# Two-layer transformer with mixture-of-experts and 4-bit quantised feed-forward, pipelined over sequences

A Trainium2 kernel in raw Bass, and a series of changes to it. Each change is traced through the code, then its result is given.

The kernel pushes B sequences through a software pipeline: body i works on layer-0 attention for sequence i, the expert feed-forward for i - 1, layer-1 attention for i - 2 and i - 3, and the quantised feed-forward for i - 3 and i - 4. PE does the matmuls and transposes into PSUM, ACT evaluates table functions and copies PSUM out, DVE combines and reduces, Pool normalises and masks, and SP moves rows by DMA. The PSUM buffers `SC`, `OT`, `MA` and `MB` are shared by several stages inside one body. Most hand-overs in the bodies are semaphore waits whose threshold comes from `count(n, per, k)`, which is n * per + k, clamped to between 0 and B * per when n is an int. Each engine runs its own in-order program, so correctness rests on those thresholds and on the engines issuing their steps in compatible orders.

## The inputs

The reference program's inputs, by name, type and shape:

~~~text
L0_attn_x: float32 [32, 256, 128]
L0_attn_W_qkv: float32 [16, 128, 24]
L0_attn_b_qkv: float32 [16, 24]
L0_attn_W_proj: float32 [128, 128]
L0_attn_b_proj: float32 [128]
L0_ffn_Wg: float32 [8, 128, 128]
L0_ffn_Wu: float32 [8, 128, 128]
L0_ffn_Wd: float32 [8, 128, 128]
L0_ffn_Wr: float32 [128, 8]
L0_ffn_temperature: float32 [1]
L1_attn_Wq: float32 [128, 128]
L1_attn_Wk: float32 [128, 128]
L1_attn_Wv: float32 [128, 128]
L1_attn_Wo: float32 [128, 128]
L1_attn_alibi_slopes: float32 [16]
L1_attn_power: float32 [1]
L1_ffn_w_gate: float32 [352, 128]
L1_ffn_w_up: float32 [352, 128]
L1_ffn_w_down: float32 [128, 352]
~~~

## The kernel

This version passes the check below. Parts that the changes do not touch are left out, as marked.

~~~python
import itertools
from contextlib import ExitStack
import numpy as np
import concourse.bass as bass
from concourse import mybir
FP32 = mybir.dt.float32
BF16 = mybir.dt.bfloat16
INT32 = mybir.dt.int32
ALU = mybir.AluOpType
ACT = mybir.ActivationFunctionType
AX = mybir.AxisListType
P = 128
T = 256
D = 128
TT = T // P
H, DH = 16, 8
PAIRS = H // 2
BLK = P + T
E, HID = 8, 128
FH = 352
FP = 88
FC = [128, 128, 96]
QB = 16
LN_EPS = 1e-5
PROB_EPS = 1e-6
NEG = -1e30
TERMS = [(0, 0), (0, 1), (1, 0), (1, 1), (0, 2), (2, 0)]
QK_ROWS = len(TERMS) * DH
K_ROWS = 96
VW = 32
CENTER = float(1.0 / np.e)
LOWER = float(0.5 - np.log(4.0 / 3.0))
UPPER = 0.5
ROUND = 1.5 * 2.0 ** 22
A1_SCALE = 16.0 / DH ** 0.5
G_MASKED = float((np.float32(-10000.0) / np.float32(10001.0) + np.float32(1.0)) * np.float32(0.5))
LEAD, LAG = 2, 4
RING0, RING1, RRING = 4, 4, 2
GH = P // VW
GROUPS = H // GH
HEADS_AT = ((0, 0), (1, 1), (1, 1), (1, 1), (1, 1), (1, 1), (1, 2), (2, 1))
QUANT_FIRST = 4
GATE_UP_AT = ((3, 0), (3, 1), (4, 0), (4, 1))
ROUTE_AT = ((5, 0), (5, 1), (7, 1))
HIDDEN_AT = ((6, 0), (6, 1), (7, 0))
class Steps:
    def __init__(self, eng, sem, per_seq, n):
        self.eng, self.sem, self.per_seq, self.n, self.k = eng, sem, per_seq, n, 0
    def mark(self, ins):
        ins.then_inc(self.sem, 1)
        self.k += 1
    def wait(self):
        self.eng.wait_ge(self.sem, self.n * self.per_seq + self.k)
    def close(self):
        assert self.k == self.per_seq, (self.sem, self.k, self.per_seq)
def build(nc, B, x, wq0, wk0, wv0, bq0, bk0, bv0, wo0, bo0, wg, wu, wd, wr, temp,
          wq1, wk1, wv1, wo1, slopes, power, fg, fu, fd, out):
    ctx = ExitStack()
    with ctx:
        def sb(name, shape, dt=FP32):
            return ctx.enter_context(nc.sbuf_tensor(name, shape, dt))
        def ps(name, shape, dt=FP32):
            return ctx.enter_context(nc.psum_tensor(name, shape, dt))
        def sem(name):
            return ctx.enter_context(nc.semaphore(name))
        WQ = {"a0": sb("wq0_sb", [P, D]), "a1": sb("wq1_sb", [P, D])}
        WK = {"a0": sb("wk0_sb", [P, D]), "a1": sb("wk1_sb", [P, D])}
        WV = {"a0": sb("wv0_sb", [P, D]), "a1": sb("wv1_sb", [P, D])}
        WO = {"a0": sb("wo0_sb", [P, D]), "a1": sb("wo1_sb", [P, D])}
# ... lines 70 to 93 left out
        PAIR_COLS = 2 * BLK
# ... lines 95 to 98 left out
        X = [sb("x_in", [P, TT, D]), sb("x_a0", [P, TT, D]), sb("x_f0", [P, TT, D]), sb("x_a1", [P, TT, D])]
# ... lines 100 to 126 left out
        PT = {"a0": pair[0:RING0], "a1": pair[RING0:RING0 + RING1]}
# ... lines 128 to 154 left out
        SC = [ps("sc0", [P, 2, 512]), ps("sc1", [P, 2, 512])]
        OT = ps("ot", [P, 2, 512])
        MA = ps("mm_a", [P, 512])
        MB = ps("mm_b", [P, 512])
        MM = {"a0": MA, "a1": MB}
# ... lines 160 to 221 left out
        def active(n):
            return not isinstance(n, int) or 0 <= n < B
        def count(n, per=1, k=None):
            k = per if k is None else k
            return max(0, min(n * per + k, B * per)) if isinstance(n, int) else n * per + k
# ... lines 227 to 235 left out
        def settle(eng):
            eng.sem_inc(settled, 1)
# ... lines 238 to 242 left out
        N_LOADS = len(loads) + 2
        @block.sync
        def _(sp):
            def load_x(n):
                sp.wait_ge(xh_ready[0], count(n - 1))
                settle(sp)
                sp.wait_ge(xb_ready, count(n - 1))
                settle(sp)
                sp.dma_start(X[0][:], x[n].rearrange("(t p) d -> p t d", p=P)).then_inc(x_loaded, 16)
            load_x(0)
            for dst, src in loads:
                sp.dma_start(dst[:], src).then_inc(w_loaded, 16)
            for i, src in enumerate((fg, fu)):
                sp.dma_start(fgu[:, i, :, :], src.rearrange("(c p) k -> p c k", p=FP)).then_inc(w_loaded, 16)
            sp.wait_ge(const_ready, 1)
            sp.dma_start(KS["a0"][QK_ROWS:QK_ROWS + 3], ones3[:]).then_inc(setup_rows, 16)
            sp.wait_ge(setup_dve, 1)
            for i in range(3):
                r = QK_ROWS + i
                sp.dma_start(QS["a1"][r:r + 1], rows[:, i]).then_inc(setup_rows, 16)
                sp.dma_start(QS["a1"][r + 3:r + 4], rows[:, 4]).then_inc(setup_rows, 16)
                sp.dma_start(KS["a1"][r:r + 1], rows[:, 3]).then_inc(setup_rows, 16)
                sp.dma_start(KS["a1"][r + 3:r + 4], rows[:, i]).then_inc(setup_rows, 16)
            sp.dma_start(QS["a1"][QK_ROWS + 6:QK_ROWS + 7], ones3[0:1]).then_inc(setup_rows, 16)
            sp.dma_start(KS["a1"][QK_ROWS + 6:QK_ROWS + 7],
                         half_row[:, None, :].to_broadcast([1, H, T])).then_inc(setup_rows, 16)
            def stack(a, n):
                sp.wait_ge(at[a, "parts_ready"], count(n))
                settle(sp)
                sp.wait_ge(at[a, "scored"], count(n - 1, PAIRS))
                settle(sp)
                for t, (i, j) in enumerate(TERMS):
                    r = t * DH
                    sp.dma_start(QS[a][r:r + DH], qkp[a][:, i, 0:T]).then_inc(at[a, "rows_landed"], 16)
                    sp.dma_start(KS[a][r:r + DH], qkp[a][:, j, T:2 * T]).then_inc(at[a, "rows_landed"], 16)
                if a == "a0":
                    sp.dma_start(QS[a][QK_ROWS:QK_ROWS + 3], QS["a1"][K_ROWS - 3:K_ROWS]).then_inc(at[a, "rows_landed"], 16)
            def stack_max(n):
                sp.wait_ge(s_mT, count(n))
                settle(sp)
                sp.dma_start(QS["a0"][QK_ROWS:QK_ROWS + 3], mT[:]).then_inc(s_m_landed, 16)
            def store(n):
                sp.wait_ge(f1_y, count(n))
                settle(sp)
                sp.dma_start(out[n].rearrange("(t p) d -> p t d", p=P), y[:]).then_inc(stored, 16)
            def body(i):
                nx, a0, f0, a1, t1, f1 = i + 1, i, i - 1, i - 2, i - 3, i - 4
                if active(a1):
                    stack("a1", a1)
                if active(nx):
                    stack("a0", nx)
                if active(i + 2) and not (isinstance(i, int) and i + 2 == 0):
                    load_x(i + 2)
                if active(nx):
                    stack_max(nx)
                if active(f1):
                    store(f1)
            run_bodies(sp, body)
            sp.wait_ge(stored, 16 * B)
        @block.tensor
        def _(pe):
            mm, turn = nc.tensor.matmul, nc.tensor.transpose
            pe.wait_ge(const_ready, 1)
            k = 0
            pe.wait_ge(setup_dve, 2)
            for g in range(2):
                turns = [turn(MM[("a0", "a1")[g]][:, c * FP:(c + 1) * FP], fgu[:, g, c, :], ident[0:FP, 0:FP])
                         for c in range(4)]
                turns[-1].then_inc(setup_T, 1)
            for c, w in enumerate(FC):
                last = turn(OT[0:w, 0, c * P:(c + 1) * P], fdn[:, c * P:c * P + w], ident[:])
            last.then_inc(setup_T, 1)
            pe.wait_ge(w_loaded, 16 * N_LOADS)
            pe.wait_ge(setup_rows, 16 * 15)
            pe.wait_ge(setup_done, 1)
            def turn_x(i, n, bank):
                pe.wait_ge(xh_ready[i], count(n))
                for t in range(TT):
                    last = turn(bank[:, t * P:(t + 1) * P], xh[i][:, t, :], ident[:])
                last.then_inc(xh_turned[i], 1)
            def make_qk(a, n):
                i = 0 if a == "a0" else 2
                bank = MM[a]
                pe.wait_ge(xT_ready[i], count(n))
                mm(bank[:, 0:P], WQ[a][:], xT[i][:, P:T], start=True, stop=True)
                mm(bank[:, P:T], WQ[a][:], xT[i][:, 0:P], start=True, stop=True)
                mm(bank[:, T:2 * T], WK[a][:], xT[i][:], start=True, stop=True).then_inc(at[a, "qk_made"], 1)
            def make_v(a, n):
                i = 0 if a == "a0" else 2
                pe.wait_ge(at[a, "qk_copied"], count(n, 4))
                if a == "a0":
                    pe.wait_ge(x_ready[1], count(n - 1))
                for t in range(TT):
                    last = mm(MB[:, t * D:(t + 1) * D], xT[i][:, t * P:(t + 1) * P], WV[a][:], start=True, stop=True)
                last.then_inc(at[a, "v_made"], 1)
            def max_scores(n, h):
                q, k, o = QS["a0"], KS["a0"], MA
                if h == 0:
                    pe.wait_ge(at["a0", "rows_landed"], 16 * count(n, 13))
                    pe.wait_ge(at["a0", "qk_copied"], count(n, 4))
                else:
                    pe.wait_ge(s_max_read, count(n, H, h))
                diag = o[:, 0:2 * T].rearrange("p (b k) -> p b k", k=T)[:, :, 0:P]
                mm(diag, identb[:], causal[:, None, :].to_broadcast([P, 2, P]), start=True, stop=False,
                   skip_group_check=True)
                mm(o[:, 0:P], q[:, h, P:T], k[:, h, 0:P], start=False, stop=False, skip_group_check=True)
                last = mm(o[:, P:BLK], q[:, h, 0:P], k[:, h, :], start=False, stop=True, skip_group_check=True)
                last.then_inc(s_max_scored, 1)
            def turn_max(n):
# ... lines 352 to 356 left out
                last.then_inc(s_m_turned, 1)
            def scores(a, n, p, slot):
                q, k = QS[a], KS[a]
                for j in range(2):
                    h, o = 2 * p + j, SC[slot][:, j]
                    mm(o[:, 0:T], k[:, h, 0:P], q[:, h, :], start=True, stop=True)
                    last = mm(o[:, T:BLK], k[:, h, P:T], q[:, h, 0:P], start=True, stop=True)
                last.then_inc(at[a, "scored"], 1)
            def scores0(n, p):
                if p == 0:
                    pe.wait_ge(s_m_landed, 16 * count(n))
                    pe.wait_ge(s_silu, count(n - 1, 2))
                else:
                    pe.wait_ge(at["a0", "p_exp"], count(n, PAIRS, p))
                scores("a0", n, p, 1)
            def scores1(n, p):
                if p == 0:
                    pe.wait_ge(at["a1", "rows_landed"], 16 * count(n, 12))
                    pe.wait_ge(x_ready[2], count(n + 1, 2))
                elif p == 1:
                    pe.wait_ge(at["a0", "p_exp"], count(n + 2, PAIRS))
                else:
                    pe.wait_ge(s_g, count(n, PAIRS, p - 1))
                scores("a1", n, p, p % 2)
            def values(a, n, g):
                if g == 0:
                    pe.wait_ge(at[a, "v_ready"], count(n))
                    pe.wait_ge(at[("a1", "on_ready") if a == "a0" else ("a0", "on_ready")], count(n - 3 if a == "a0" else n + 2))
                pe.wait_ge(at[a, "p_ready"], count(n, PAIRS, 2 * g + 2))
                for t in range(TT):
                    for j in range(GH):
                        h = GH * g + j
                        pt, c = PT[a][(h // 2) % len(PT[a])], VW * j
                        o = OT[c:c + VW, g // 2, (g % 2) * T:(g % 2 + 1) * T]
                        cols, src = (T, pt[:, h % 2, 0:T]) if t == 0 else (P, pt[:, h % 2, T:BLK])
                        last = mm(o[:, 0:cols], V[a][:, t, h, :], src, start=t == 0, stop=t == 1,
                                  tile_position=(0, c))
                last.then_inc(at[a, "p_used"], 1)
# ... lines 395 to 410 left out
            def project(a, n):
                pe.wait_ge(at[a, "onT_ready"], count(n))
                for t in range(TT):
                    last = mm(MB[:, t * D:(t + 1) * D], onT[a][:, t * P:(t + 1) * P], WO[a][:], start=True, stop=True)
                last.then_inc(at[a, "projected"], 1)
            def route(n):
                pe.wait_ge(xT_ready[1], count(n))
                for t in range(TT):
                    last = mm(MB[:, t * E:(t + 1) * E], xT[1][:, t * P:(t + 1) * P], Wr[:], start=True, stop=True)
                last.then_inc(s_routed, 1)
            def gates(n, half):
                pe.wait_ge(s_g, count(n - 2, PAIRS, PAIRS - 1 + half))
                for e in range(4 * half, 4 * half + 4):
                    o = SC[half][:, (e // 2) % 2, (e % 2) * T:(e % 2 + 1) * T]
                    last = mm(o, Wg[:, e, :], xT[1][:], start=True, stop=True)
                last.then_inc(s_gate, 1)
            def ups(n, u):
                if u < 2:
                    pe.wait_ge(s_silu, count(n, 2, 1))
                else:
                    pe.wait_ge(s_h, count(n, 4, u - 1))
                for e in (2 * u, 2 * u + 1):
                    last = mm(SC[0][:, u % 2, (e % 2) * T:(e % 2 + 1) * T], Wu[:, e, :], xT[1][:], start=True, stop=True)
                last.then_inc(s_up, 1)
            def downs(n, u):
                t, half = u // 2, u % 2
                if u < 2:
                    pe.wait_ge(s_h, count(n, 4, 3 + u))
# ... lines 439 to 444 left out
            def f1_gate_up(n, k):
# ... lines 446 to 448 left out
                else:
                    pe.wait_ge(f1_copied, count(n, 4, k))
                mm(MB[:, 0:FH], xT[3][:, t * P:(t + 1) * P], WguT[:, g, :], start=True, stop=True).then_inc(f1_up, 1)
            def f1_turn(n, t):
                if t == 0:
# ... lines 454 to 461 left out
            def f1_project(n):
# ... lines 463 to 467 left out
                last.then_inc(f1_down, 1)
            def between(i, p, j):
                nx, a0, t1, f1 = i + 1, i, i - 3, i - 4
                if active(a0):
                    if (p, j) == (0, 0):
                        turn_normalised("a0", a0)
                    if (p, j) == (0, 1):
                        project("a0", a0)
                    if (p, j) == ROUTE_AT[0]:
                        pe.wait_ge(at["a0", "v_ready"], count(nx))
                        pe.wait_ge(f1_copied, count(t1, 4))
                        turn_x(1, a0, MB)
                    if (p, j) == ROUTE_AT[1]:
                        route(a0)
                if active(nx) and (p, j) == (1, 1):
                    make_v("a0", nx)
                if active(t1):
                    if (p, j) == (2, 1):
                        pe.wait_ge(at["a0", "v_ready"], count(nx))
                        pe.wait_ge(x_ready[1], count(a0))
                        pe.wait_ge(x_ready[3], count(t1))
                        turn_x(3, t1, MB)
                    if (p, j) in GATE_UP_AT:
                        f1_gate_up(t1, GATE_UP_AT.index((p, j)))
                if active(f1):
                    if (p, j) in HIDDEN_AT[:2]:
                        f1_turn(f1, HIDDEN_AT.index((p, j)))
                    if (p, j) == HIDDEN_AT[2]:
                        f1_project(f1)
            def body(i):
# ... lines 498 to 505 left out
                for p in range(PAIRS + 2):
                    if active(a0) and p < PAIRS:
                        scores0(a0, p)
                    if active(f0) and p < 8:
                        ups(f0, p) if p < 4 else downs(f0, p - 4)
                    if p == 0:
                        if active(a1):
                            make_qk("a1", a1)
                    if p == 1:
                        if active(nx):
                            make_qk("a0", nx)
                        if active(t1):
                            values("a1", t1, GROUPS - 1)
                        if active(a1):
                            make_v("a1", a1)
                    if active(t1):
                        if p == 2:
                            turn_out("a1", t1)
                        if p == 3:
                            turn_normalised("a1", t1)
                        if p == 5:
                            project("a1", t1)
                    if active(a0) and p >= 3 and p % 2 == 1:
                        values("a0", a0, (p - 3) // 2)
                if active(a1):
                    scores1(a1, 0)
                if active(a0):
                    turn_out("a0", a0)
                if active(a1):
                    scores1(a1, 1)
                heads = iter(range(H))
                between(i, 0, 0)
                for p in range(PAIRS):
                    for j in range(2):
                        if active(nx):
                            for h in itertools.islice(heads, HEADS_AT[p][j]):
                                max_scores(nx, h)
                        between(i, *((p, 1) if j == 0 else (p + 1, 0)))
                    if active(a1) and p + 2 < PAIRS:
                        scores1(a1, p + 2)
                    if active(a1) and p >= 3 and p % 2 == 1:
                        values("a1", a1, (p - 3) // 2)
                if active(a0):
                    gates(a0, 0)
# ... lines 550 to 555 left out
        def _(act):
            A = nc.scalar.activation
            nc.scalar.preload_act_table_set("natural_log_exp_and_others")
            act.wait_ge(w_loaded, 16 * N_LOADS)
            def copy_xT(i, n, bank):
                act.wait_ge(xh_turned[i], count(n))
                nc.scalar.copy(xT[i][:], bank[:, 0:T]).then_inc(xT_ready[i], 1)
            def copy_qk(a, n):
                act.wait_ge(at[a, "qk_made"], count(n))
                for j, b in enumerate((bq, bk)):
                    dst, src = qk32[a][:, j * T:(j + 1) * T], MM[a][:, j * T:(j + 1) * T]
                    if a == "a0":
                        ins = A(dst, src, ACT.Identity, bias=b[:])
                    else:
                        ins = A(dst, src, ACT.Identity, scale=A1_SCALE if j == 0 else 1.0)
                    ins.then_inc(at[a, "qk_copied"], 1)
                act.wait_ge(at[a, "rows_landed"], 16 * count(n - 1, 13 if a == "a0" else 12))
                for j, b in enumerate((bq, bk)):
                    dst, src = qkp[a][:, 0, j * T:(j + 1) * T], MM[a][:, j * T:(j + 1) * T]
                    if a == "a0":
                        ins = A(dst, src, ACT.Identity, bias=b[:])
                    else:
                        ins = A(dst, src, ACT.Identity, scale=A1_SCALE if j == 0 else 1.0)
                    ins.then_inc(at[a, "qk_copied"], 1)
            def copy_max(n):
                act.wait_ge(s_m_turned, count(n))
                nc.scalar.copy(mT[:], MA[0:3 * H, 0:P].bitcast(BF16)).then_inc(s_mT, 1)
            def exp_pair(n, p):
                act.wait_ge(at["a0", "scored"], count(n, PAIRS, p + 1))
                act.wait_ge(at["a0", "p_used"], count(n, GROUPS, p // 2 + 1 - RING0 // 2))
                A(PT["a0"][p % RING0][:], SC[1][:, :, 0:BLK], ACT.Exp, scale=DH ** -0.5).then_inc(at["a0", "p_exp"], 1)
            def a1_abs(n, p):
                r = rcp[p % RRING][:]
                act.wait_ge(at["a1", "scored"], count(n, PAIRS, p + 1))
                act.wait_ge(s_g, count(n, PAIRS, p + 1 - RRING))
                A(r, SC[p % 2][:, :, 0:BLK], ACT.Abs, bias=mhalf[:, 0:1]).then_inc(s_abs, 1)
            def a1_rcp(n, p):
                r = rcp[p % RRING][:]
                act.wait_ge(s_abs, count(n, PAIRS, p + 1))
                A(r, r, ACT.Ln, bias=1.0).then_inc(s_log, 1)
                act.wait_ge(s_log, count(n, PAIRS, p + 1))
                A(r, r, ACT.Exp, scale=-1.0).then_inc(s_rcp, 1)
            def copy_out(a, n):
                act.wait_ge(at[a, "p_used"], count(n, GROUPS))
                nc.scalar.copy(ots[a][:].rearrange("p (b c) -> p b c", b=2), OT[:]).then_inc(at[a, "ot_copied"], 1)
            def copy_onT(a, n):
                act.wait_ge(at[a, "on_turned"], count(n))
                nc.scalar.copy(onT[a][:], MB[:, 0:T]).then_inc(at[a, "onT_ready"], 1)
# ... lines 604 to 606 left out
            def route_weights(n):
                act.wait_ge(s_dist, count(n))
                A(wexp[:], dist[:], ACT.Exp, scale=-10.0)
                A(fbx[:], dist[:], ACT.Exp, scale=-1.0 / 0.3).then_inc(s_wexp, 1)
            def silu_gates(n, half):
                act.wait_ge(s_gate, count(n, 2, half + 1))
                A(sg[:, 4 * half:4 * half + 4, :].rearrange("p (b e) t -> p b (e t)", b=2), SC[half][:],
                  ACT.Silu).then_inc(s_silu, 1)
            def f1_copy(n, k):
                act.wait_ge(f1_up, count(n, 4, k + 1))
                act.wait_ge(f1_hm, count(n - 1))
                dst = (fgr, fur)[k % 2]
                nc.scalar.copy(dst[:, k // 2, :], MB[:, 0:FH]).then_inc(f1_copied, 1)
            def f1_copy_hT(n, t):
                act.wait_ge(f1_hturned, count(n, 2, t + 1))
                nc.scalar.copy(hqT[:, t, 0:2, :], MB[:, 0:2 * P].rearrange("p (c k) -> p c k", k=P))
                nc.scalar.copy(hqT[0:FC[2], t, 2, :], MB[0:FC[2], 2 * P:3 * P]).then_inc(f1_hT, 1)
            def between(i, p, j):
                a0, t1, f1 = i, i - 3, i - 4
                if active(a0):
                    if (p, j) == (0, 0):
                        copy_onT("a0", a0)
                    if (p, j) == ROUTE_AT[0]:
                        copy_xT(1, a0, MB)
                    if (p, j) == ROUTE_AT[1]:
                        route_exp(a0)
                    if (p, j) == ROUTE_AT[2]:
                        route_weights(a0)
                if active(t1):
                    if (p, j) == (2, 1):
                        copy_xT(3, t1, MB)
                    if (p, j) in GATE_UP_AT:
                        f1_copy(t1, GATE_UP_AT.index((p, j)))
                if active(f1) and (p, j) in HIDDEN_AT[:2]:
                    f1_copy_hT(f1, HIDDEN_AT.index((p, j)))
            def body(i):
# ... lines 643 to 646 left out
                    copy_xT(0, nx, MA)
                for p in range(PAIRS):
                    if active(a0):
                        exp_pair(a0, p)
                    if active(a1) and p == 0:
                        copy_qk("a1", a1)
                    if active(nx) and p == 1:
                        copy_qk("a0", nx)
                    if active(t1):
                        if p == 1:
                            copy_out("a1", t1)
                        if p == 4:
                            copy_onT("a1", t1)
                if active(a0):
                    copy_out("a0", a0)
                for p in range(PAIRS):
                    if active(a1):
                        a1_abs(a1, p)
                    if p > 0:
                        between(i, p, 0)
                    if active(a1):
                        a1_rcp(a1, p)
                    if p == 0:
                        between(i, p, 0)
                    between(i, p, 1)
                if active(t1):
                    act.wait_ge(f1_copied, count(t1, 4))
                    A(fgr[:], fgr[:], ACT.Silu).then_inc(f1_silu, 1)
                if active(a0):
                    silu_gates(a0, 0)
# ... lines 677 to 683 left out
        def _(dve):
            V_ = nc.vector
            def quant(st, src, dst, cols, rows_=P, done=None):
                nb = cols // QB
                blk = lambda z: z.rearrange("p (b k) -> p b k", k=QB)
                wide = lambda z: z[0:rows_, 0:nb][:, :, None].to_broadcast([rows_, nb, QB])
                v, m = qv[:].rearrange("p t f -> p (t f)")[0:rows_, 0:cols], qm[:].rearrange("p t f -> p (t f)")[0:rows_, 0:cols]
                st.mark(V_.tensor_reduce(qmax[0:rows_, 0:nb], blk(src), AX.X, ALU.max, apply_absolute_value=True))
                yield
                st.wait()
                st.mark(V_.tensor_scalar(qsc[0:rows_, 0:nb], qmax[0:rows_, 0:nb], 1.0 / 6.0, 1e-12, ALU.mult, ALU.max))
                yield
                st.wait()
                st.mark(V_.reciprocal(qinv[0:rows_, 0:nb], qsc[0:rows_, 0:nb]))
                yield
                st.wait()
                st.mark(V_.tensor_scalar(qinv[0:rows_, 0:nb], qinv[0:rows_, 0:nb], 1.0 - 2.0 ** -24, None, ALU.mult))
                yield
                st.wait()
                st.mark(V_.tensor_tensor(blk(v), blk(src), wide(qinv), ALU.mult))
                yield
                st.wait()
                st.mark(V_.tensor_scalar(m.bitcast(INT32), v.bitcast(INT32), 0x7F800000, None, ALU.bitwise_and))
                yield
                st.wait()
                st.mark(V_.tensor_scalar(m, m, 1.0, ROUND, ALU.max, ALU.mult))
                yield
                st.wait()
                st.mark(V_.tensor_tensor(v, v, m, ALU.add))
                yield
                st.wait()
                st.mark(V_.tensor_tensor(v, v, m, ALU.subtract))
                yield
                st.wait()
                last = V_.tensor_tensor(blk(dst), blk(v), wide(qsc), ALU.mult)
                if done is None:
                    st.mark(last)
                else:
                    last.then_inc(done, 1)
            def run(steps):
                for _ in steps:
                    pass
            class Setup:
                def __init__(self):
                    self.k = 0
                def mark(self, ins):
                    self.k += 1
                    ins.then_inc(setup_pool, 1)
                def wait(self):
                    dve.wait_ge(setup_pool, self.k)
            st = Setup()
            dve.wait_ge(w_loaded, 16 * N_LOADS)
            dve.wait_ge(const_ready, 1)
            st.mark(V_.reciprocal(ntinv[:], tempb[:]))
            st.wait()
            st.mark(V_.tensor_scalar(ntinv[:], ntinv[:], -1.0, None, ALU.mult))
            for a in ("a0", "a1"):
                st.mark(V_.memset(V[a][:], 0.0))
                st.wait()
                st.mark(V_.memset(V[a][:, :, :, DH:DH + 1], 1.0))
            st.mark(V_.tensor_copy(slope_b[:, 0], slope[:]))
            st.wait()
            st.mark(V_.tensor_tensor(slope_r[:], slope[:], slope_b[:, 0], ALU.subtract))
            st.wait()
            st.mark(V_.tensor_copy(slope_b[:, 1], slope_r[:]))
            st.wait()
# ... lines 750 to 754 left out
                st.mark(V_.tensor_scalar(rows[:, 4, :, (1 - t) * P:(2 - t) * P],
                                         posi[:, None, t * P:(t + 1) * P].to_broadcast([1, H, P]), -1.0, None, ALU.mult))
            st.mark(V_.memset(half_row[:], 0.5))
            st.mark(V_.tensor_copy(rows[:, 3], posi[:, None, :].to_broadcast([1, H, T])))
            st.wait()
            V_.memset(xb[:, 0, 0:1], 0.0).then_inc(setup_dve, 1)
            for g in range(2):
                w = fgu[:, g].rearrange("p c k -> p (c k)")
                run(quant(st, w, w, 4 * D, FP))
                st.wait()
            run(quant(st, fdn[:], fdn[:], FH))
            st.wait()
            V_.memset(xb[:, 0, 0:1], 0.0).then_inc(setup_dve, 1)
            dve.wait_ge(setup_T, 3)
            for g in range(2):
                st.mark(V_.tensor_copy(WguT[:, g, :], MM[("a0", "a1")[g]][:, 0:FH]))
            for c, w in enumerate(FC):
                st.mark(V_.tensor_copy(WdT[0:w, c, :], OT[0:w, 0, c * P:(c + 1) * P]))
            st.wait()
            V_.memset(xb[:, 0, 0:1], 0.0).then_inc(setup_done, 1)
            def norm(i, n):
                if i == 0:
                    dve.wait_ge(x_loaded, 16 * count(n))
                else:
                    dve.wait_ge(x_ready[i], count(n, 2 if i == 2 else 1))
                st = Steps(dve, ln_step[i], 2, n)
                for t in range(TT):
                    st.mark(V_.bn_stats(stats[i][:, t, :], X[i][:, t, :]))
                st.wait()
                settle(dve)
                V_.bn_aggr(mv[i][:, 0, :], stats[i][:, 0, :])
                V_.bn_aggr(mv[i][:, 1, :], stats[i][:, 1, :]).then_inc(mv_ready[i], 1)
                st.close()
            def split(a, n):
                dve.wait_ge(at[a, "qk_copied"], count(n, 4))
                st = Steps(dve, at[a, "split_step"], 2, n)
                dve.wait_ge(at[a, "rows_landed"], 16 * count(n - 1, 13 if a == "a0" else 12))
# ... lines 792 to 799 left out
            def copy_v(a, n):
                dve.wait_ge(at[a, "v_made"], count(n))
                dve.wait_ge(at[a, "p_used"], count(n - 1, GROUPS))
                src = MB[:, 0:TT * D].rearrange("p (t h d) -> p t h d", t=TT, d=DH)
                dst = V[a][:, :, :, 0:DH]
# ... lines 805 to 812 left out
            def read_max(n, h):
                dve.wait_ge(s_max_scored, count(n, H, h + 1))
                V_.tensor_reduce(mx3[:, h, :], MA[:, 0:BLK].rearrange("p (b k) -> p b k", k=P), AX.X,
                                 ALU.max).then_inc(s_max_read, 1)
# ... lines 817 to 828 left out
                st.wait()
                V_.tensor_tensor(mparts[:, :, 2, :], mxr[:], mparts[:, :, 1, :], ALU.subtract).then_inc(s_mparts, 1)
                st.close()
            def g_pair(n, p):
                dve.wait_ge(s_rcp, count(n, PAIRS, p + 1))
                dve.wait_ge(at["a1", "p_used"], count(n, GROUPS, p // 2 + 1 - RING1 // 2))
                V_.scalar_tensor_tensor(PT["a1"][p % RING1][:], SC[p % 2][:, :, 0:BLK], 0.5, rcp[p % RRING][:],
                                        ALU.max, ALU.mult).then_inc(s_g, 1)
            def normalise(a, n):
                dve.wait_ge(at[a, "ot_turned"], count(n))
                st = Steps(dve, at[a, "dve_step"], 2, n)
                o = OT[:].rearrange("p t (h c) -> p t h c", c=32)
                if a == "a0":
                    st.mark(V_.tensor_copy(rden[a][:], o[:, :, :, DH]))
                else:
                    st.mark(V_.tensor_scalar(rden[a][:], o[:, :, :, DH], PROB_EPS, None, ALU.add))
                st.wait()
                st.mark(V_.reciprocal(rden[a][:], rden[a][:]))
                st.wait()
                for t in range(TT):
                    ins = V_.tensor_tensor(on[a][:, t].rearrange("p (h d) -> p h d", d=DH), o[:, t, :, 0:DH],
                                           rden[a][:, t, :, None].to_broadcast([P, H, DH]), ALU.mult)
                ins.then_inc(at[a, "on_ready"], 1)
                st.close()
            def residual(a, n):
                dve.wait_ge(at[a, "projected"], count(n))
                src = MB[:, 0:TT * D].rearrange("p (t d) -> p t d", d=D)
                if a == "a0":
                    dve.wait_ge(xb_ready, count(n))
                    dve.wait_ge(x_ready[2], count(n - 1, 2))
                    V_.tensor_tensor(X[1][:], src, xb[:], ALU.add).then_inc(x_ready[1], 1)
                else:
                    dve.wait_ge(x3_copied, count(n - 1))
                    V_.tensor_tensor(X[3][:], src, x2_kept[:], ALU.add).then_inc(x_ready[3], 1)
# ... lines 863 to 911 left out
            def hidden(n, u):
                dve.wait_ge(s_up, count(n, 4, u + 1))
                dve.wait_ge(s_silu, count(n, 2, u // 2 + 1))
                view = lambda z: z[:, 2 * u:2 * u + 2, :].rearrange("p e t -> p (e t)")
                V_.tensor_tensor(view(hg), SC[0][:, u % 2], view(sg), ALU.mult).then_inc(s_h, 1)
            acc_step = sem("f0_acc_step")
            acc = sb("f0_acc", [P, TT, D])
            def combine(n, u, between):
                t, half = u // 2, u % 2
                dve.wait_ge(s_down, count(n, 4, u + 1))
                if u == 0:
                    dve.wait_ge(f0_step, count(n, F0))
                for e in range(4 * half, 4 * half + 4):
                    if e > 0:
                        dve.wait_ge(acc_step, count(n, TT * (E - 1), t * (E - 1) + e))
                    if e == E - 1:
                        dve.wait_ge(x2_copied, count(n - 1))
                    ins = V_.scalar_tensor_tensor(X[2][:, t, :] if e == E - 1 else acc[:, t, :], SC[0][:, half, (e % 4) * D:(e % 4 + 1) * D],
                                                  wts[:, t, e:e + 1], X[1][:, t, :] if e == 0 else acc[:, t, :], ALU.mult,
                                                  ALU.add)
                    if e < E - 1:
                        ins.then_inc(acc_step, 1)
                    else:
                        ins.then_inc(x_ready[2], 1)
                    next(between, None)
                if half == 0:
                    dve.wait_ge(acc_step, count(n, TT * (E - 1), t * (E - 1) + 4))
                else:
                    dve.wait_ge(x_ready[2], count(n, 2, t + 1))
                dve.sem_inc(s_comb, 1)
            FX, FQ = 9, 9
# ... lines 943 to 960 left out
            def body(i):
# ... lines 962 to 975 left out
                if active(f0):
                    hidden(f0, 1)
                if active(a1):
                    copy_v("a1", a1)
                if active(t1):
                    normalise("a1", t1)
                for u in (2, 3):
                    if active(f0):
                        hidden(f0, u)
                    next(split0, None)
                    next(quant_h, None)
                run(split0)
                run(quant_h)
                if active(t1):
                    residual("a1", t1)
                    norm(3, t1)
                if active(f0):
                    for u in range(4):
                        combine(f0, u, quant_x if u > 1 else none)
                run(quant_x)
                if active(a0):
                    normalise("a0", a0)
                heads = iter(range(H))
                for p in range(PAIRS):
                    if active(f0) and p == 0:
                        norm(2, f0)
                    if active(a0):
                        if p == 1:
                            residual("a0", a0)
                            norm(1, a0)
                        if p == ROUTE_AT[2][0]:
                            st = route_dist(a0)
                    if active(nx) and p == 2:
                        copy_v("a0", nx)
                    if active(i + 2) and p == 5:
                        norm(0, i + 2)
                    heads_here = list(itertools.islice(heads, sum(HEADS_AT[p]))) if active(nx) else []
                    for h in heads_here[:HEADS_AT[p][0]]:
                        read_max(nx, h)
                    if active(a1):
                        g_pair(a1, p)
                    for h in heads_here[HEADS_AT[p][0]:]:
                        read_max(nx, h)
                    if p == HIDDEN_AT[2][0] and active(f1):
                        f1_residual(f1)
                if active(nx):
                    max_parts(nx)
                if active(a0):
# ... lines 1024 to 1026 left out
        def _(pool):
            G = nc.gpsimd
            step = sem("setup_gpsimd")
            for k, ins in enumerate([
                G.memset(ident[:], 0.0), G.memset(causal[:], 0.0), G.memset(tri[:], 1.0), G.memset(mhalf[:], -0.5),
                G.memset(ones3[:], 1.0), G.iota(posi[:], [[1, T]], base=0, channel_multiplier=0),
                G.memset(QS["a0"][:], 0.0), G.memset(KS["a0"][:], 0.0), G.memset(QS["a1"][:], 0.0),
                G.memset(KS["a1"][:], 0.0)]):
                ins.then_inc(step, 1)
            pool.wait_ge(step, 10)
            G.affine_select(out=ident[:], in_=ident[:], compare_op=ALU.not_equal, fill=1.0, base=0,
                            pattern=[[-1, P]], channel_multiplier=1).then_inc(step, 1)
            G.affine_select(out=causal[:], in_=causal[:], compare_op=ALU.is_ge, fill=NEG, base=0,
                            pattern=[[-1, P]], channel_multiplier=1).then_inc(step, 1)
            G.affine_select(out=tri[:], in_=tri[:], compare_op=ALU.is_gt, fill=0.0, base=0,
                            pattern=[[1, E], [-1, E]], channel_multiplier=0).then_inc(step, 1)
            pool.wait_ge(step, 13)
            G.tensor_copy(identb[:], ident[:]).then_inc(const_ready, 1)
            pool.wait_ge(w_loaded, 16 * N_LOADS)
            pool.wait_ge(setup_done, 1)
            def apply_norm(i, n):
                pool.wait_ge(mv_ready[i], count(n))
                settle(pool)
                G.tensor_scalar(veps[i][:], mv[i][:, :, 1], 1.0, LN_EPS, ALU.mult, ALU.add).then_inc(pool_step[i], 1)
                pool.wait_ge(pool_step[i], count(n))
                G.tensor_tensor(rstd[i][:], veps[i][:], mhalf[:], ALU.pow).then_inc(rstd_ready[i], 1)
                pool.wait_ge(rstd_ready[i], count(n))
                pool.wait_ge(xh_turned[i], count(n - 1))
# ... lines 1055 to 1059 left out
            def add_bias(n):
                pool.wait_ge(x_loaded, 16 * count(n))
                pool.wait_ge(x_ready[1], count(n - 1))
                G.tensor_tensor(xb[:], X[0][:], bo[:, None, :].to_broadcast([P, TT, D]), ALU.add).then_inc(xb_ready, 1)
            def mask(z, fill):
                settle(pool)
# ... lines 1066 to 1069 left out
            def mask_exp(n, p):
                pool.wait_ge(at["a0", "p_exp"], count(n, PAIRS, p + 1))
                mask(PT["a0"][p % RING0][:], zero).then_inc(at["a0", "p_ready"], 1)
            def prob_pair(n, p, square):
                pool.wait_ge(s_g, count(n, PAIRS, p + 1))
                z = PT["a1"][p % RING1]
                mask(z[:], g_masked).then_inc(s_gm, 1)
                pool.wait_ge(s_gm, count(n, PAIRS, p + 1))
                if square:
                    ins = G.tensor_tensor(z[:], z[:], z[:], ALU.mult)
# ... lines 1080 to 1125 left out
def kernel(L0_attn_x, L0_attn_W_qkv, L0_attn_b_qkv, L0_attn_W_proj, L0_attn_b_proj, L0_ffn_Wg, L0_ffn_Wu,
# ... lines 1127 to 1132 left out
    W = np.asarray(L0_attn_W_qkv)
# ... lines 1134 to 1152 left out
    aps = {k: nc.dram_tensor(f"in_{k}", v.shape, mybir.dt.from_np(v.dtype), kind="ExternalInput").ap()
           for k, v in arrays.items()}
    out = nc.dram_tensor("out", x.shape, FP32, kind="ExternalOutput").ap()
# ... lines 1156 to 1159 left out
~~~

## The check

Each version is built for the chip and then run in the instruction-level simulator with its race detector on. The run must end, and the outputs must be finite and agree with the reference within bounds. A version can fail by a data race (a PSUM bank conflict among them), a semaphore race, a deadlock, NaN or inf, wrong values, a read of memory that it has not written, or a refusal by the build. The simulator fills memory that was never written with NaN and refuses most reads of bytes that still belong to an earlier tile.

## Change 1, to the kernel above

~~~diff
--- before.py
+++ after.py
@@ -365,19 +365,19 @@
             def scores0(n, p):
                 if p == 0:
                     pe.wait_ge(s_m_landed, 16 * count(n))
-                    pe.wait_ge(s_silu, count(n - 1, 2))
+                    pe.wait_ge(s_silu, count(n - 1, 2, 1))
                 else:
                     pe.wait_ge(at["a0", "p_exp"], count(n, PAIRS, p))
                 scores("a0", n, p, 1)
             def scores1(n, p):
                 if p == 0:
                     pe.wait_ge(at["a1", "rows_landed"], 16 * count(n, 12))
+                    pe.wait_ge(at["a0", "p_exp"], count(n + 2, PAIRS))
+                elif p == 1:
                     pe.wait_ge(x_ready[2], count(n + 1, 2))
-                elif p == 1:
-                    pe.wait_ge(at["a0", "p_exp"], count(n + 2, PAIRS))
                 else:
                     pe.wait_ge(s_g, count(n, PAIRS, p - 1))
-                scores("a1", n, p, p % 2)
+                scores("a1", n, p, (p + 1) % 2)
             def values(a, n, g):
                 if g == 0:
                     pe.wait_ge(at[a, "v_ready"], count(n))
@@ -421,12 +421,12 @@
             def gates(n, half):
                 pe.wait_ge(s_g, count(n - 2, PAIRS, PAIRS - 1 + half))
                 for e in range(4 * half, 4 * half + 4):
-                    o = SC[half][:, (e // 2) % 2, (e % 2) * T:(e % 2 + 1) * T]
+                    o = SC[1 - half][:, (e // 2) % 2, (e % 2) * T:(e % 2 + 1) * T]
                     last = mm(o, Wg[:, e, :], xT[1][:], start=True, stop=True)
                 last.then_inc(s_gate, 1)
             def ups(n, u):
                 if u < 2:
-                    pe.wait_ge(s_silu, count(n, 2, 1))
+                    pe.wait_ge(s_silu, count(n, 2))
                 else:
                     pe.wait_ge(s_h, count(n, 4, u - 1))
                 for e in (2 * u, 2 * u + 1):
@@ -512,10 +512,10 @@
                         if active(a1):
                             make_qk("a1", a1)
                     if p == 1:
+                        if active(t1):
+                            values("a1", t1, GROUPS - 1)
                         if active(nx):
                             make_qk("a0", nx)
-                        if active(t1):
-                            values("a1", t1, GROUPS - 1)
                         if active(a1):
                             make_v("a1", a1)
                     if active(t1):
@@ -588,7 +588,7 @@
                 r = rcp[p % RRING][:]
                 act.wait_ge(at["a1", "scored"], count(n, PAIRS, p + 1))
                 act.wait_ge(s_g, count(n, PAIRS, p + 1 - RRING))
-                A(r, SC[p % 2][:, :, 0:BLK], ACT.Abs, bias=mhalf[:, 0:1]).then_inc(s_abs, 1)
+                A(r, SC[(p + 1) % 2][:, :, 0:BLK], ACT.Abs, bias=mhalf[:, 0:1]).then_inc(s_abs, 1)
             def a1_rcp(n, p):
                 r = rcp[p % RRING][:]
                 act.wait_ge(s_abs, count(n, PAIRS, p + 1))
@@ -610,7 +610,7 @@
                 A(fbx[:], dist[:], ACT.Exp, scale=-1.0 / 0.3).then_inc(s_wexp, 1)
             def silu_gates(n, half):
                 act.wait_ge(s_gate, count(n, 2, half + 1))
-                A(sg[:, 4 * half:4 * half + 4, :].rearrange("p (b e) t -> p b (e t)", b=2), SC[half][:],
+                A(sg[:, 4 * half:4 * half + 4, :].rearrange("p (b e) t -> p b (e t)", b=2), SC[1 - half][:],
                   ACT.Silu).then_inc(s_silu, 1)
             def f1_copy(n, k):
                 act.wait_ge(f1_up, count(n, 4, k + 1))
@@ -650,11 +650,11 @@
                         exp_pair(a0, p)
                     if active(a1) and p == 0:
                         copy_qk("a1", a1)
+                    if active(t1) and p == 1:
+                        copy_out("a1", t1)
                     if active(nx) and p == 1:
                         copy_qk("a0", nx)
                     if active(t1):
-                        if p == 1:
-                            copy_out("a1", t1)
                         if p == 4:
                             copy_onT("a1", t1)
                 if active(a0):
@@ -832,7 +832,7 @@
             def g_pair(n, p):
                 dve.wait_ge(s_rcp, count(n, PAIRS, p + 1))
                 dve.wait_ge(at["a1", "p_used"], count(n, GROUPS, p // 2 + 1 - RING1 // 2))
-                V_.scalar_tensor_tensor(PT["a1"][p % RING1][:], SC[p % 2][:, :, 0:BLK], 0.5, rcp[p % RRING][:],
+                V_.scalar_tensor_tensor(PT["a1"][p % RING1][:], SC[(p + 1) % 2][:, :, 0:BLK], 0.5, rcp[p % RRING][:],
                                         ALU.max, ALU.mult).then_inc(s_g, 1)
             def normalise(a, n):
                 dve.wait_ge(at[a, "ot_turned"], count(n))
~~~

The change swaps which half of SC serves each parity of the a1 score pairs and each half of the gates, adjusts the matching waits, and issues values and copy_out for a1 ahead of a0's make_qk and copy_qk. Two things are to be checked: whether every writer of SC[0] and SC[1] waits for that bank's last reader, and whether the tensor and scalar queues still meet without a cycle.

After the diff `scores1` writes pair p to `SC[(p + 1) % 2]`, and `a1_abs` and `g_pair` read that half. Pair 0 enters `SC[1]`, last read by the eighth `exp_pair`, and `count(n + 2, PAIRS)` on `p_exp` covers all eight. Pair 1 enters `SC[0]`, last read by `combine`, whose read for t = 1, e = 7 gives the second `x_ready[2]` increment. From pair 2 on, `s_g` at `p - 1` covers pair p - 2, the same half.

`gates` half 0 writes `SC[1]` after seven `g_pair` calls, hence after pair 6; half 1 writes `SC[0]` after eight, hence after pair 7. `scores0` needs the first `silu_gates` only; `ups` writes `SC[0]` and waits for both. In bodies 0 and 1 the `s_g` wait of `gates` clamps to 0; there `values("a0", a0, 3)` has already put PE behind the eighth `exp_pair`, and the `xT[1]` that `gates` reads comes from `norm(1, a0)`, which DVE issues after `combine`. Once a0 has run out, the waits of `ups` on `s_silu` and of `values` on `p_ready` put `scores1` behind the last readers of the body before. So the last readers are covered.

At p == 1 PE issues `scores0(a0, 1)`, `values("a1", t1, GROUPS - 1)`, `make_qk("a0", nx)`. ACT issues `exp_pair(a0, 1)`, `copy_out("a1", t1)`, `copy_qk("a0", nx)`, so both queues meet in one order. `values` waits for eight pairs whose `g_pair` calls stand in the previous body, so no circle forms.

Verdict: it passes the check.

Result: the version passed the check.

## Change 2, to the kernel above

~~~diff
--- before.py
+++ after.py
@@ -983,9 +983,9 @@
                     if active(f0):
                         hidden(f0, u)
                     next(split0, None)
-                    next(quant_h, None)
                 run(split0)
-                run(quant_h)
+                if active(f0):
+                    combine(f0, 0, none)
                 if active(t1):
                     residual("a1", t1)
                     norm(3, t1)
~~~

The change takes the next and run calls on quant_h out of this part of the vector body and places a combine(f0, 0, none) call before residual("a1", t1). Two things are to be checked: whether combine runs once for each u, so that acc_step and s_comb match their counts, and whether quant_h is run to its end before its result is used.

The loop `for u in range(4):` with its `combine` call is untouched, so in each body with f0 active DVE issues `combine(f0, 0, none)`, then `residual` and `norm(3, t1)` if t1 is active, then u = 0, 1, 2, 3. That is five calls for four halves. In body 1, f0 is sequence 0. The first call reads `SC[0][:, 0]`, brings `acc_step` to 4 and raises `s_comb` to 1, which marks that half as read.

The second call for u = 0 waits for `s_down` at `count(0, 4, 1)` = 1 and for `f0_step`, both long met, and reads `SC[0][:, 0]` again at e = 0. The results of `downs(0, 2)` go to that same bank, because `combine(0, 2)` reads half 0. DVE first asks for `s_down` 3 in that later call. Nothing puts the repeated read before or after PE's new write of the bank.

`quant_h` loses its `next` and its `run`, and no printed line drives it any more. That is a second fault, but the f1 work for sequence 0 trails f0 by at least two bodies, so the clash on `SC[0]` is met first.

Verdict: it fails with a data race.

Result: the version failed with a data race.

~~~text
PsumBankConflict: PSUM bank conflict (core 0): DVE READ(sc0) and the earlier PE WRITE(sc0) both use PSUM bank 0, partitions 0-31, and nothing orders them: the earlier instruction is PE instruction #281 and engine DVE is only synchronized with PE instructions through #258. Two engines may not access one 2048-byte PSUM bank within the same 32-partition quadrant at the same time, reads included and whether or not their bytes overlap (here partitions 0-127 on PE and 0-127 on DVE): the bank is one single-ported RAM per partition and the hardware does not arbitrate. On trn2 the NEFF runs to completion and NRT reports TRAINIUM_NC_ERROR_TYPE_PSUM_COLLISION (NRT_EXEC_COMPLETED_WITH_ERR, code 1004), a colliding read can return corrupted data and a colliding Activation or DVE write is mostly dropped; measured for every pairing of a PE write, an Activation read or write and a DVE read or write in one block, clean across quadrants and across banks. Order the two with a semaphore wait, or put them on different banks. (neuron-cc's scheduler fences such pairs, in a pass concourse does not run; Tile serializes the accesses to each PSUM bank.)
[cut]
~~~

## Change 3, on top of change 1

~~~diff
--- before.py
+++ after.py
@@ -41,7 +41,7 @@
 HEADS_AT = ((0, 0), (1, 1), (1, 1), (1, 1), (1, 1), (1, 1), (1, 2), (2, 1))
 QUANT_FIRST = 4
 GATE_UP_AT = ((3, 0), (3, 1), (4, 0), (4, 1))
-ROUTE_AT = ((5, 0), (5, 1), (7, 1))
+ROUTE_AT = ((5, 0), (5, 1), (6, 1))
 HIDDEN_AT = ((6, 0), (6, 1), (7, 0))
 class Steps:
     def __init__(self, eng, sem, per_seq, n):
@@ -255,8 +255,8 @@
             for i, src in enumerate((fg, fu)):
                 sp.dma_start(fgu[:, i, :, :], src.rearrange("(c p) k -> p c k", p=FP)).then_inc(w_loaded, 16)
             sp.wait_ge(const_ready, 1)
+            sp.wait_ge(setup_dve, 1)
             sp.dma_start(KS["a0"][QK_ROWS:QK_ROWS + 3], ones3[:]).then_inc(setup_rows, 16)
-            sp.wait_ge(setup_dve, 1)
             for i in range(3):
                 r = QK_ROWS + i
                 sp.dma_start(QS["a1"][r:r + 1], rows[:, i]).then_inc(setup_rows, 16)
@@ -303,18 +303,18 @@
         def _(pe):
             mm, turn = nc.tensor.matmul, nc.tensor.transpose
             pe.wait_ge(const_ready, 1)
-            k = 0
-            pe.wait_ge(setup_dve, 2)
-            for g in range(2):
-                turns = [turn(MM[("a0", "a1")[g]][:, c * FP:(c + 1) * FP], fgu[:, g, c, :], ident[0:FP, 0:FP])
-                         for c in range(4)]
-                turns[-1].then_inc(setup_T, 1)
-            for c, w in enumerate(FC):
-                last = turn(OT[0:w, 0, c * P:(c + 1) * P], fdn[:, c * P:c * P + w], ident[:])
-            last.then_inc(setup_T, 1)
             pe.wait_ge(w_loaded, 16 * N_LOADS)
             pe.wait_ge(setup_rows, 16 * 15)
-            pe.wait_ge(setup_done, 1)
+            def turn_fp4_weights():
+                pe.wait_ge(setup_dve, 2)
+                for g in range(2):
+                    for c in range(4):
+                        last = turn(SC[g][:, 0, c * FP:(c + 1) * FP], fgu[:, g, c, :], ident[0:FP, 0:FP])
+                    last.then_inc(setup_T, 1)
+                for c, w in enumerate(FC):
+                    last = turn(OT[0:w, 0, c * P:(c + 1) * P], fdn[:, c * P:c * P + w], ident[:])
+                last.then_inc(setup_T, 1)
+                pe.wait_ge(setup_done, 1)
             def turn_x(i, n, bank):
                 pe.wait_ge(xh_ready[i], count(n))
                 for t in range(TT):
@@ -527,6 +527,8 @@
                             project("a1", t1)
                     if active(a0) and p >= 3 and p % 2 == 1:
                         values("a0", a0, (p - 3) // 2)
+                if isinstance(i, int) and i == -1:
+                    turn_fp4_weights()
                 if active(a1):
                     scores1(a1, 0)
                 if active(a0):
@@ -732,15 +734,17 @@
                 def wait(self):
                     dve.wait_ge(setup_pool, self.k)
             st = Setup()
+            st.mark(V_.memset(QS["a0"][:], 0.0))
+            st.mark(V_.memset(KS["a0"][:], 0.0))
+            for a in ("a0", "a1"):
+                st.mark(V_.memset(V[a][:], 0.0))
+                st.wait()
+                st.mark(V_.memset(V[a][:, :, :, DH:DH + 1], 1.0))
             dve.wait_ge(w_loaded, 16 * N_LOADS)
             dve.wait_ge(const_ready, 1)
             st.mark(V_.reciprocal(ntinv[:], tempb[:]))
             st.wait()
             st.mark(V_.tensor_scalar(ntinv[:], ntinv[:], -1.0, None, ALU.mult))
-            for a in ("a0", "a1"):
-                st.mark(V_.memset(V[a][:], 0.0))
-                st.wait()
-                st.mark(V_.memset(V[a][:, :, :, DH:DH + 1], 1.0))
             st.mark(V_.tensor_copy(slope_b[:, 0], slope[:]))
             st.wait()
             st.mark(V_.tensor_tensor(slope_r[:], slope[:], slope_b[:, 0], ALU.subtract))
@@ -758,20 +762,21 @@
             st.mark(V_.tensor_copy(rows[:, 3], posi[:, None, :].to_broadcast([1, H, T])))
             st.wait()
             V_.memset(xb[:, 0, 0:1], 0.0).then_inc(setup_dve, 1)
-            for g in range(2):
-                w = fgu[:, g].rearrange("p c k -> p (c k)")
-                run(quant(st, w, w, 4 * D, FP))
-                st.wait()
-            run(quant(st, fdn[:], fdn[:], FH))
-            st.wait()
-            V_.memset(xb[:, 0, 0:1], 0.0).then_inc(setup_dve, 1)
-            dve.wait_ge(setup_T, 3)
-            for g in range(2):
-                st.mark(V_.tensor_copy(WguT[:, g, :], MM[("a0", "a1")[g]][:, 0:FH]))
-            for c, w in enumerate(FC):
-                st.mark(V_.tensor_copy(WdT[0:w, c, :], OT[0:w, 0, c * P:(c + 1) * P]))
-            st.wait()
-            V_.memset(xb[:, 0, 0:1], 0.0).then_inc(setup_done, 1)
+            def quantise_weights():
+                for g in range(2):
+                    w = fgu[:, g].rearrange("p c k -> p (c k)")
+                    run(quant(st, w, w, 4 * D, FP))
+                    st.wait()
+                run(quant(st, fdn[:], fdn[:], FH))
+                st.wait()
+                V_.memset(y[:, 0, 0:1], 0.0).then_inc(setup_dve, 1)
+                dve.wait_ge(setup_T, 3)
+                for g in range(2):
+                    st.mark(V_.tensor_copy(WguT[:, g, :], SC[g][:, 0, 0:FH]))
+                for c, w in enumerate(FC):
+                    st.mark(V_.tensor_copy(WdT[0:w, c, :], OT[0:w, 0, c * P:(c + 1) * P]))
+                st.wait()
+                V_.memset(y[:, 0, 0:1], 0.0).then_inc(setup_done, 1)
             def norm(i, n):
                 if i == 0:
                     dve.wait_ge(x_loaded, 16 * count(n))
@@ -983,15 +988,20 @@
                     if active(f0):
                         hidden(f0, u)
                     next(split0, None)
-                    next(quant_h, None)
                 run(split0)
-                run(quant_h)
+                if isinstance(i, int) and i == -1:
+                    quantise_weights()
+                if active(f0):
+                    combine(f0, 0, none)
                 if active(t1):
                     residual("a1", t1)
                     norm(3, t1)
                 if active(f0):
-                    for u in range(4):
-                        combine(f0, u, quant_x if u > 1 else none)
+                    combine(f0, 1, quant_h)
+                run(quant_h)
+                if active(f0):
+                    for u in (2, 3):
+                        combine(f0, u, quant_x)
                 run(quant_x)
                 if active(a0):
                     normalise("a0", a0)
~~~

The change moves the quantising and transposing of the fp4 weights into body -1, using SC, adds vector memsets of QS["a0"] and KS["a0"], and reorders other setup, routing and combine steps. Two things are to be checked: whether each engine that waits on setup_done can do so without holding up work that leads to it, and whether all memsets of QS["a0"] and KS["a0"] are ordered.

`setup_done` gets its one increment at the end of `quantise_weights`, now in body -1 behind `dve.wait_ge(setup_T, 3)`. PE gives `setup_T` in `turn_fp4_weights`, behind `make_qk("a0", nx)`, which waits for `xT_ready[0]`, so for the normalised rows of sequence 0. Pool still stands at `pool.wait_ge(setup_done, 1)` ahead of every `apply_norm`. Pool waits for DVE, DVE for PE, and PE for Pool: a deadlock. It lies after the constants and the weight loads.

Earlier still come the memsets. DVE's first instruction is now `st.mark(V_.memset(QS["a0"][:], 0.0))`, with no wait before it. Pool's setup list keeps `G.memset(QS["a0"][:], 0.0)` as its seventh entry, also with no wait before it; `pool.wait_ge(step, 10)` follows the list. DVE's wait for `const_ready` comes only after its own memsets. Two engines write the whole of `QS["a0"]` unordered, and `KS["a0"]` likewise.

Both write zeros, so neither order would change the bytes. The race detector's rule is broken at the first such pair, before any engine reaches the circle.

Verdict: it fails with a data race.

Result: the version failed with a data race.

~~~text
RaceCondition: Single-core race (core 0)
WRITE(QS_a0) without proper synchronization with prior op WRITE(QS_a0) which is DVE instruction #1, but this WRITE is only synchronized with DVE instructions through #0.
Prior Instruction I-4789 : DVE Memset out=[dt.uint32@QS_a0_set:[[2048, 96], [1, 2048]]] mode=Const constant=0  update:S[setup_pool]++1
Current Instruction I-7413 :  PL Memset out=[dt.bfloat16@QS_a0_set:[[4096, 96], [1, 4096]]] mode=Const constant=0  update:S[setup_gpsimd]++1
~~~

## Change 4, to the kernel above

~~~diff
--- before.py
+++ after.py
@@ -339,7 +339,7 @@
                 q, k, o = QS["a0"], KS["a0"], MA
                 if h == 0:
                     pe.wait_ge(at["a0", "rows_landed"], 16 * count(n, 13))
-                    pe.wait_ge(at["a0", "qk_copied"], count(n, 4))
+                    pe.wait_ge(at["a0", "qk_copied"], count(n, 2))
                 else:
                     pe.wait_ge(s_max_read, count(n, H, h))
                 diag = o[:, 0:2 * T].rearrange("p (b k) -> p b k", k=T)[:, :, 0:P]
~~~

The change lowers the qk_copied threshold that max_scores waits for at h == 0 from count(n, 4) to count(n, 2). Two things are to be checked: whether the waits before the first matmul into MA order it behind all four copy_qk reads of that sequence, and whether split holds at["a0", "parts_ready"], and so rows_landed, behind the last of those copies.

`copy_qk("a0", n)` reads `MA` four times, two copies into `qk32` and two into `qkp`, each adding 1 to `qk_copied`, so sequence n ends at 4n + 4. The new threshold `count(n, 2)` is 2n + 2: two copies for n = 0, and already met from n = 1 on. It no longer orders the first matmul into `MA` behind the copies. The line above it remains: `rows_landed` at `16 * count(n, 13)`.

`stack("a0", n)` issues 6 * 2 + 1 = 13 DMAs of 16 increments, so that total needs every one of sequence n. SP issues them after `parts_ready` reaches `count(n)`. Some of those DMAs read `qkp[a][:, 0, ...]`, which the third and fourth copies write, and `parts_ready` is SP's only wait in `stack` for sequence n; `scored` there counts n - 1. `split`, which prepares the parts, opens with `dve.wait_ge(at[a, "qk_copied"], count(n, 4))`, that is 4n + 4.

The chain is four copies, `split`, `parts_ready`, thirteen DMAs, `rows_landed`, first matmul. All four reads of `MA` have finished before PE overwrites it.

Verdict: it passes the check.

Result: the version passed the check.

## Change 5, to the kernel above

~~~diff
--- before.py
+++ after.py
@@ -588,7 +588,7 @@
                 r = rcp[p % RRING][:]
                 act.wait_ge(at["a1", "scored"], count(n, PAIRS, p + 1))
                 act.wait_ge(s_g, count(n, PAIRS, p + 1 - RRING))
-                A(r, SC[p % 2][:, :, 0:BLK], ACT.Abs, bias=mhalf[:, 0:1]).then_inc(s_abs, 1)
+                A(r, SC[(p + 1) % 2][:, :, 0:BLK], ACT.Abs, bias=mhalf[:, 0:1]).then_inc(s_abs, 1)
             def a1_rcp(n, p):
                 r = rcp[p % RRING][:]
                 act.wait_ge(s_abs, count(n, PAIRS, p + 1))
~~~

The change makes a1_abs read SC[(p + 1) % 2] in place of SC[p % 2], with its waits and its output rcp unchanged. Two things are to be checked: whether a1_abs reads the bank into which scores1 wrote pair p and from which g_pair takes it, and whether its waits on scored and s_g order that read against the matmuls that write the same bank.

`scores1` calls `scores("a1", n, p, p % 2)`, so pair 0 goes to `SC[0]` and pair 1 to `SC[1]`; `g_pair` takes `SC[p % 2]`. `a1_abs(0, 0)` now reads `SC[1]`, where `scores0` left layer-0 scores. The denominator in `rcp[0]` would belong to another matrix than the numerator `g_pair` reads, so the values are wrong as well.

The order fails at the same read. `a1_abs(0, 0)` waits for `scored` at 1, which the matmuls into `SC[0]` give, and for `s_g` at `count(0, 8, -1)`, which clamps to 0. On PE, `scores1(0, 1)` writes `SC[1]` after `p_exp` at `count(2, 8)` = 24 (for B of at least 3). ACT issues that 24th exponential before `a1_abs(0, 0)`, so the wait says nothing of the new read. PE's next `s_g` wait, for pair 2, comes later.

ACT's read and PE's write of `SC[1]` thus run unordered on the same banks and partitions. The Trainium skill's PSUM page states that the hardware does not arbitrate such a pair: it raises a collision error, and the reader mostly gets wrong data.

Verdict: it fails with a data race.

Result: the version failed with a data race.

~~~text
PsumBankConflict: PSUM bank conflict (core 0): PE WRITE(sc1) and the earlier Activation READ(sc1) both use PSUM bank 2, partitions 0-31, and nothing orders them: the earlier instruction is Activation instruction #70 and engine PE is only synchronized with Activation instructions through #69. Two engines may not access one 2048-byte PSUM bank within the same 32-partition quadrant at the same time, reads included and whether or not their bytes overlap (here partitions 0-127 on Activation and 0-127 on PE): the bank is one single-ported RAM per partition and the hardware does not arbitrate. On trn2 the NEFF runs to completion and NRT reports TRAINIUM_NC_ERROR_TYPE_PSUM_COLLISION (NRT_EXEC_COMPLETED_WITH_ERR, code 1004), a colliding read can return corrupted data and a colliding Activation or DVE write is mostly dropped; measured for every pairing of a PE write, an Activation read or write and a DVE read or write in one block, clean across quadrants and across banks. Order the two with a semaphore wait, or put them on different banks. (neuron-cc's scheduler fences such pairs, in a pass concourse does not run; Tile serializes the accesses to each PSUM bank.)
[cut]
~~~
